# A change to a kernel

A Trainium2 kernel in raw Bass. Each change is traced through the code before it is run; then its result is given, and at the end why.

## The inputs

From the reference program:

~~~python
kernel_name = 'mk_conv_preact_d1_conv_nchw256_r2_d849b3'
_drawn_inputs = setup_inputs
def setup_inputs(seed: int=0):
    np.random.seed(seed)
    _w = jnp.asarray
    def _rec_inputs():
        import jax
        import jax.numpy as jnp
        _gk = jax.random.key(seed)
        x = -0.0002091 + 1 * jax.random.normal(jax.random.fold_in(_gk, 1), (32, 128, 56, 56), jnp.float32)
        return x
    x = _rec_inputs()
    def _L0_conv_setup():
        import jax, jax.numpy as jnp
        import numpy as np
        THRESHOLD = 0.05
        def _quantize(weight, Wp, Wn):
            max_val = jnp.max(jnp.abs(weight))
            safe_max = jnp.where(max_val > 0, max_val, jnp.ones_like(max_val))
            w_norm = jnp.where(max_val > 0, weight / safe_max, weight)
            delta = THRESHOLD * jnp.max(jnp.abs(w_norm))
            tern = jnp.where(w_norm > delta, 1.0, jnp.where(w_norm < -delta, -1.0, 0.0)).astype(weight.dtype)
            wq = jnp.where(tern > 0, Wp[0] * tern, jnp.where(tern < 0, Wn[0] * tern, tern))
            return wq
        key = jax.random.key(seed)
        k1, k2, k3 = jax.random.split(key, 3)
        x = jax.random.normal(k1, (32, 128, 56, 56), dtype=jnp.float32)
        weight = jax.random.normal(k2, (128, 128, 3, 3), dtype=jnp.float32) * 0.05
        bias = jax.random.normal(k3, (128,), dtype=jnp.float32) * 0.01
        Wp = jnp.ones((1,), dtype=jnp.float32)
        Wn = jnp.ones((1,), dtype=jnp.float32)
        return {'x': x, 'weight': weight, 'bias': bias, 'Wp': Wp, 'Wn': Wn}
    _L0_conv_all = _L0_conv_setup()
    _L0_conv_in = {k: v for k, v in _L0_conv_all.items() if k in ('weight', 'bias', 'Wp', 'Wn')}
    del _L0_conv_all
    return {'x': x, 'L0_conv_weight': _L0_conv_in['weight'], 'L0_conv_bias': _L0_conv_in['bias'], 'L0_conv_Wp': _L0_conv_in['Wp'], 'L0_conv_Wn': _L0_conv_in['Wn']}
def setup_inputs(seed=0):
    import zlib
    import numpy as np
    out = dict(_drawn_inputs(seed))
    spreads = {}
    factors = {'L0_conv_bias': 174.019}
    for name, (base, spread) in spreads.items():
        noise = np.random.default_rng([zlib.crc32(name.encode()), seed]).standard_normal(out[name].shape)
        drawn = base * np.exp(spread * noise) if base else spread * noise
        out[name] = jnp.asarray(drawn.astype(out[name].dtype))
    for name, factor in factors.items():
        out[name] = (out[name] * factor).astype(out[name].dtype)
    return out
~~~

## The kernel

This version passes the check below. Parts that the changes do not touch are left out, as marked.

~~~python
from contextlib import ExitStack
import concourse.bass as bass
from concourse import mybir
P = 128
GROUPS = 32
EPS = 1e-5
THRESHOLD = 0.05
NORM_SCALE = 256.0
X_BUFS = 4
# ... lines 10 to 16 stand in the diff
ALU = mybir.AluOpType
ACT = mybir.ActivationFunctionType
F16 = mybir.dt.float16
F32 = mybir.dt.float32
I32 = mybir.dt.int32
AX_X = mybir.AxisListType.X
def conv_preact_kernel(nc, x, weight, bias, wp, wn, out):
    N_IMG, CH, H, W = x.shape
    TAPS = 3
# ... lines 26 to 36 stand in the diff
        def sb(name, shape, dt=F32):
            return ctx.enter_context(nc.sbuf_tensor(name, shape, dt))
# ... lines 39 to 48 stand in the diff
        w_pos = sb("w_pos", [P, P, TAPS, TAPS], F16)
        w_neg = sb("w_neg", [P, P, TAPS, TAPS], F16)
        w_sum = sb("w_sum", [P, TAPS, P], F16)
        w_mid = sb("w_mid", [P, TAPS, P], F16)
        w_comb = sb("w_comb", [P, 4, TAPS, P], F16)
        w_lhsT = sb("w_lhsT", [P, 4, TAPS, P], F16)
        ident = sb("ident", [P, P], F16)
        group_mean = sb("group_mean", [P, P])
        w_absmax = sb("w_absmax", [P, 1])
        w_max = sb("w_max", [P, 1])
        w_consts = sb("w_consts", [P, 8])
        bias_sb = sb("bias_sb", [P, 1])
        wp_sb = sb("wp_sb", [P, 1])
        wn_sb = sb("wn_sb", [P, 1])
        equal = sb("equal", [P, 1])
        differ = sb("differ", [1, 1], I32)
        no_bias = sb("no_bias", [P, 1])
        root_of_zero = sb("root_of_zero", [P, 1])
        out_scale = sb("out_scale", [P, 2, 2])
# ... lines 68 to 87 stand in the diff
        y_stored = [[sem(f"y_stored{b}_{h}") for h in range(HALVES)] for b in range(2)]
        w_loaded = sem("w_loaded")
        scalars_loaded = sem("scalars_loaded")
        consts_step = sem("consts_step")
        consts_ready = sem("consts_ready")
        w_max_local = sem("w_max_local")
        w_max_ready = sem("w_max_ready")
        w_step = sem("w_step")
        flag_ready = sem("flag_ready")
        scale_ready = sem("scale_ready")
        zero_ready = sem("zero_ready")
        w_comb_ready = sem("w_comb_ready")
# ... lines 100 to 109 stand in the diff
        newton_ready = sem("newton_ready")
        scale_of_x_ready = sem("scale_of_x_ready")
        edges_ready = sem("edges_ready")
        plane_ready = [sem(f"plane_ready{j}") for j in range(4)]
        hi_ready = [sem(f"hi_ready{j}") for j in range(4)]
        lo_ready = [sem(f"lo_ready{j}") for j in range(4)]
        product_done = [sem(f"product_done{j}") for j in range(4)]
        c_ready = sem("c_ready")
        d_ready = sem("d_ready")
        even_done = sem("even_done")
        last_residual = sem("last_residual")
        odd_done = sem("odd_done")
        def wait(eng, s, value):
            if not (isinstance(value, int) and value <= 0):
                eng.wait_ge(s, value)
        class Image:
            def __init__(self, q, j):
                self.buf = j % X_BUFS
                self.turn = q + j // X_BUFS
                self.pair = j % 2
                self.q, self.j = q, j
            def count(self, per=1, plus=0):
                return self.q * (per * X_BUFS) + (self.j * per + plus)
            def pair_turns(self, per, plus=0):
                return self.q * (per * X_BUFS // 2) + (self.j // 2 * per + plus)
            def half(self, h, per=1, plus=0):
                return self.count(HALVES * per, h * per + plus)
        def slots(p, eng, emit):
            q0 = p * N_IMG // X_BUFS
            def edge_slot(k):
                emit(*[Image(q0, k + d) if 0 <= k + d < N_IMG else None for d in range(-1, 3)])
            for k in range(-1, 2):
                edge_slot(k)
            with eng.Fori(q0, q0 + N_IMG // X_BUFS - 1) as q:
                for j in range(2, X_BUFS + 2):
                    emit(*[Image(q, j + d) for d in range(-1, 3)])
# ... lines 146 to 161 stand in the diff
            sp.dma_start(w_raw, weight.rearrange("o i h w -> o (i h w)")).then_inc(w_loaded, 16)
            sp.dma_start(bias_sb[:], bias.rearrange("(c a) -> c a", a=1)).then_inc(scalars_loaded, 16)
            sp.dma_start(wp_sb[:], wp.rearrange("(a b) -> a b", a=1).broadcast_to([P, 1])).then_inc(scalars_loaded, 16)
            sp.dma_start(wn_sb[:], wn.rearrange("(a b) -> a b", a=1).broadcast_to([P, 1])).then_inc(scalars_loaded, 16)
            def run(p):
                def half_of(t, h):
                    return t[:, 2 * ROWS * h:2 * ROWS * (h + 1), :].rearrange("p h w -> p (h w)")
                def in_dram(t, img, h):
                    return t[img.count(plus=-p * N_IMG)][:, h * 2 * COLS:(h + 1) * 2 * COLS]
                def residuals(img, plus):
                    return img.pair_turns(16, plus - 16 * p * (img.pair == (N_IMG - 1) % 2))
                def load(img, h):
                    wait(sp, residual_added[img.pair][h], residuals(img, 16 - 16 * (X_BUFS // 2)))
                    sp.dma_start(half_of(x_sb[img.buf], h), in_dram(x_dram, img, h)).then_inc(x_loaded[img.buf], 16)
                def store(img, h, last):
                    if last:
                        sp.wait_ge(even_done, img.half(h, 1, 1))
                        sp.wait_ge(odd_done, img.half(h, 1, 1))
                    else:
                        sp.wait_ge(residual_added[img.pair][h], residuals(img, 16))
                    sp.dma_start(in_dram(out_dram, img, h), half_of(y_sb[img.pair], h)).then_inc(y_stored[img.pair][h], 16)
                def load_first_output(img):
                    for s in plane_ready + [edges_ready, sumsq_ready]:
                        sp.wait_ge(s, img.count(plus=1))
                    for h in range(HALVES):
                        sp.dma_start(half_of(x_sb[img.buf], h), in_dram(out_dram, img, h)).then_inc(prev_loaded[img.buf], 16)
                def emit(prev, now, nxt, far):
# ... lines 189 to 191 left out
                    if far:
                        load(far, 0)
                        load(far, 1)
                    if prev:
                        store(prev, 0, last=not now)
                        store(prev, 1, last=not now)
# ... lines 198 to 200 left out
                for b in range(2):
                    for h in range(HALVES):
# ... lines 203 to 208 left out
        def _(pool):
            nc.gpsimd.memset(group_mean[:], -1.0 / GROUP_N).then_inc(consts_step, 1)
            nc.gpsimd.memset(ident[:], 0.0).then_inc(consts_step, 1)
            pool.wait_ge(consts_step, 2)
            per = P // GROUPS
            g = group_mean[:].rearrange("p (g c) -> p g c", c=per)
            nc.gpsimd.affine_select(out=g, in_=g, compare_op=ALU.is_ge, fill=0.0, base=0,
                                    pattern=[[-per, GROUPS], [0, per]], channel_multiplier=1).then_inc(consts_step, 1)
            nc.gpsimd.affine_select(out=ident[:], in_=ident[:], compare_op=ALU.not_equal, fill=1.0, base=0,
                                    pattern=[[-1, P]], channel_multiplier=1).then_inc(consts_ready, 1)
            pool.wait_ge(consts_step, 3)
            nc.gpsimd.affine_select(out=g, in_=g, compare_op=ALU.is_ge, fill=0.0, base=per - 1,
                                    pattern=[[per, GROUPS], [0, per]], channel_multiplier=-1).then_inc(consts_ready, 1)
# ... lines 222 to 236 stand in the diff
                    if not isinstance(written, int):
                        written, loaded = pool.to_reg(written), pool.to_reg(loaded)
                    pool.wait_ge(consts_ready, 2)
                    pool.wait_ge(even_done, written)
                    pool.wait_ge(odd_done, written)
                    if p:
                        pool.wait_ge(prev_loaded[img.buf], loaded)
# ... lines 244 to 270 stand in the diff
            with pool.If(pool.value_load(differ[0:1, 0:1], min_val=0, max_val=1) != 0):
                run(1)
        @block.scalar
        def _(act):
# ... lines 275 to 322 stand in the diff
                    nc.scalar.activation(junk[:], x_sb[img.buf][:].rearrange("p h w -> p (h w)"), ACT.Square,
                                         bias=negmean[:, b_slice(img)],
# ... lines 325 to 363 stand in the diff
            with act.If(act.value_load(differ[0:1, 0:1], min_val=0, max_val=1) != 0):
                run(1)
        @block.vector
        def _(dve):
            nc.vector.memset(no_bias[:], 0.0).then_inc(zero_ready, 1)
            steps = [0]
            def step(ins):
                steps[0] += 1
                ins.then_inc(w_step, 1)
                dve.wait_ge(w_step, steps[0])
            dve.wait_ge(w_loaded, 16)
            pos = w_pos[:].rearrange("p c h w -> p (c h w)")
            neg = w_neg[:].rearrange("p c h w -> p (c h w)")
            nc.vector.tensor_reduce(w_absmax[:], w_raw, AX_X, ALU.max, apply_absolute_value=True).then_inc(w_max_local, 1)
            dve.wait_ge(scalars_loaded, 48)
            nc.vector.tensor_tensor(differ[:], wp_sb[0:1, :], wn_sb[0:1, :], ALU.not_equal).then_inc(flag_ready, 1)
            nc.vector.tensor_scalar(out_scale[:, 0, 0:1], wp_sb[:], 1.0 / NORM_SCALE, None, ALU.mult)
            nc.vector.tensor_scalar(out_scale[:, 0, 1:2], wp_sb[:], -1.0 / NORM_SCALE, None, ALU.mult)
            nc.vector.tensor_scalar(out_scale[:, 1, 0:1], wn_sb[:], -1.0 / NORM_SCALE, None, ALU.mult)
            nc.vector.tensor_scalar(out_scale[:, 1, 1:2], wn_sb[:], 1.0 / NORM_SCALE, None, ALU.mult).then_inc(scale_ready, 1)
# ... lines 384 to 387 left out
            step(nc.vector.tensor_tensor(col[1], w_max[:], col[0], ALU.add))
            step(nc.vector.reciprocal(col[2], col[1]))
            nc.vector.tensor_scalar(w_raw, w_raw, col[2], None, ALU.mult)
            step(nc.vector.tensor_scalar(col[3], w_max[:], col[2], THRESHOLD, ALU.mult, ALU.mult))
            step(nc.vector.tensor_scalar(col[4], col[3], -1.0, None, ALU.mult))
            step(nc.vector.tensor_scalar(neg, w_raw, col[4], equal[:], ALU.is_lt, ALU.mult))
            step(nc.vector.scalar_tensor_tensor(pos, w_raw, col[3], neg, ALU.is_gt, ALU.subtract))
            nc.vector.tensor_scalar(neg, w_raw, col[4], None, ALU.is_lt)
            def combine(p):
                w = [(w_neg if p else w_pos)[:, :, kh, :].rearrange("p c k -> p k c") for kh in range(TAPS)]
                wait(dve, w_turned, 4 * p)
                step(nc.vector.tensor_tensor(w_sum[:], w[0], w[2], ALU.add))
                step(nc.vector.tensor_scalar(w_sum[:], w_sum[:], 0.5, None, ALU.mult))
# ... lines 401 to 407 stand in the diff
                    for j in js:
# ... lines 409 to 424 stand in the diff
                    dve.wait_ge(std_ready, img.count(plus=1))
                    nc.vector.reciprocal(rstd0[:, b], std[:, b]).then_inc(rstd_ready, 1)
# ... lines 427 to 495 stand in the diff
            with dve.If(dve.value_load(differ[0:1, 0:1], min_val=0, max_val=1) != 0):
                combine(1)
                run(1)
        @block.tensor
        def _(pe):
            def run(p):
                def turn_weights():
                    pe.wait_ge(w_comb_ready, p + 1)
                    for j in range(4):
                        for kw in range(TAPS):
                            ins = nc.tensor.matmul(turned_ps(j)[:, kw * P:(kw + 1) * P], w_comb[:, j, kw, :], ident[:],
                                                   start=True, stop=True)
# ... lines 508 to 580 stand in the diff
            pe.wait_ge(flag_ready, 1)
            with pe.If(pe.value_load(differ[0:1, 0:1], min_val=0, max_val=1) != 0):
                run(1)
_INS = ['x', 'L0_conv_weight', 'L0_conv_bias', 'L0_conv_Wp', 'L0_conv_Wn']
def kernel(**inputs):
    import numpy as _np
    import concourse.bacc as _bacc
    from concourse import mybir as _mybir
    from concourse.bass_utils import run_bass_kernel_spmd as _run
    nc = _bacc.Bacc("TRN2", target_bir_lowering=False, num_devices=1)
    arrays, args = {}, []
    for name in _INS:
# ... lines 593 to 600 left out
~~~

## The check

Each version is built for the chip and then run in the instruction-level simulator with its race detector on. The run must end, and the outputs must be finite and agree with the reference within bounds. A version can fail by a data race, a semaphore race, a deadlock, NaN or inf, wrong values, a read of memory that it has not written, or a refusal by the build. The simulator fills memory that was never written with NaN and refuses most reads of bytes that still belong to an earlier tile.

## Change 1, to the kernel above

~~~diff
--- before.py
+++ after.py
@@ -10,7 +10,8 @@
 HALVES = 2
 C, D, A, B = range(4)
 EVEN, ODD = range(2)
-CUTS = (2, 1, 1, 1)
+BANKS = 4
+VAR_COL, MEAN_COL = 510, 511
 HI, LO = range(2)
 PSUM_BANK = 512
 WARM_UP = 11
@@ -26,11 +27,12 @@
     PAIRS = H // 2
     ROWS = PAIRS // HALVES
     COLS = ROWS * W
-    ROWS0 = PSUM_BANK // W
+    BANK_ROWS = PAIRS // BANKS
+    BANK_COLS = BANK_ROWS * W
     GROUP_N = CH // GROUPS * H * W
     assert CH == P and weight.shape == (P, P, TAPS, TAPS) and PAIRS % HALVES == 0
     assert N_IMG % X_BUFS == 0 and N_IMG >= 2 * X_BUFS
-    assert ROWS0 < ROWS and (ROWS - ROWS0) * W < PSUM_BANK - 2
+    assert PAIRS % BANKS == 0 and BANK_COLS <= VAR_COL and TAPS * P <= PSUM_BANK
     x_dram = x.rearrange("n c h w -> n c (h w)")
     out_dram = out.rearrange("n c h w -> n c (h w)")
     with ExitStack() as ctx:
@@ -39,10 +41,10 @@
         def sem(name):
             return ctx.enter_context(nc.semaphore(name))
         x_sb = [sb(f"x{b}", [P, H, W]) for b in range(X_BUFS)]
-        plane = [[sb(f"plane{b}_{j}", [P, PAIRS, W]) for j in range(4)] for b in range(2)]
+        plane = [sb(f"plane{j}", [P, PAIRS, W]) for j in range(4)]
         parts = sb("parts", [P, 2, 4, 2, PAIRS, W], F16)
-        c_sb = sb("c_sb", [P, HALVES, ROWS, W])
-        d_sb = sb("d_sb", [P, HALVES, ROWS, W])
+        c_sb = sb("c_sb", [P, BANKS, BANK_ROWS, W])
+        d_sb = sb("d_sb", [P, BANKS, BANK_ROWS, W])
         y_sb = [sb(f"y{b}", [P, H, W]) for b in range(2)]
         junk = sb("junk", [P, H * W], F16)
         w_raw = y_sb[1][:].rearrange("p h w -> p (h w)")[:, 0:P * TAPS * TAPS]
@@ -68,20 +70,19 @@
         sums = sb("sums", [P, X_BUFS, 2])
         negmean = sb("negmean", [P, X_BUFS])
         neg2mean = sb("neg2mean", [P, X_BUFS])
-        mean = sb("mean", [P, X_BUFS])
-        var_eps = sb("var_eps", [P, X_BUFS])
+        neg_var = sb("neg_var", [P, X_BUFS])
         std = sb("std", [P, X_BUFS])
         rstd0 = sb("rstd0", [P, X_BUFS])
         newton = sb("newton", [P, X_BUFS])
         norm_scale = sb("norm_scale", [P, X_BUFS])
-        rows_ps = [[ctx.enter_context(nc.psum_tensor(f"{name}_rows{h}", [P, 2 * PSUM_BANK], F32))
-                    for name in ("even", "odd")] for h in range(HALVES)]
-        FIRST_COL = PSUM_BANK - ROWS0 * W
-        var_ps = rows_ps[0][EVEN][:, 2 * PSUM_BANK - 2:2 * PSUM_BANK - 1]
-        mean_ps = rows_ps[0][EVEN][:, 2 * PSUM_BANK - 1:2 * PSUM_BANK]
-        first_mean_ps = rows_ps[1][ODD][:, 2 * PSUM_BANK - 1:2 * PSUM_BANK]
-        def product_ps(h, odd, r0=0, r1=ROWS):
-            return rows_ps[h][odd][:, FIRST_COL + r0 * W:FIRST_COL + r1 * W].rearrange("p (r w) -> p r w", w=W)
+        even_ps = ctx.enter_context(nc.psum_tensor("even_rows", [P, BANKS * PSUM_BANK], F32))
+        odd_ps = ctx.enter_context(nc.psum_tensor("odd_rows", [P, BANKS * PSUM_BANK], F32))
+        STATS_BANK = (BANKS - 1) * PSUM_BANK
+        var_ps = odd_ps[:, STATS_BANK + VAR_COL:STATS_BANK + VAR_COL + 1]
+        mean_ps = odd_ps[:, STATS_BANK + MEAN_COL:STATS_BANK + MEAN_COL + 1]
+        def product_ps(odd, b0=0, b1=BANKS):
+            banks = (odd_ps if odd else even_ps)[:].rearrange("p (b c) -> p b c", c=PSUM_BANK)
+            return banks[:, b0:b1, 0:BANK_COLS].rearrange("p b (r w) -> p b r w", w=W)
         x_loaded = [sem(f"x_loaded{b}") for b in range(X_BUFS)]
         prev_loaded = [sem(f"prev_loaded{b}") for b in range(X_BUFS)]
         residual_added = [[sem(f"residual_added{b}_{h}") for h in range(HALVES)] for b in range(2)]
@@ -100,10 +101,10 @@
         w_turned = sem("w_turned")
         w_ready = sem("w_ready")
         sum_ready = sem("sum_ready")
-        first_mean_summed = sem("first_mean_summed")
+        mean_summed = sem("mean_summed")
         negmean_ready = sem("negmean_ready")
         sumsq_ready = sem("sumsq_ready")
-        summed = sem("summed")
+        var_summed = sem("var_summed")
         var_ready = sem("var_ready")
         std_ready = sem("std_ready")
         rstd_ready = sem("rstd_ready")
@@ -146,16 +147,13 @@
             for k in range(N_IMG - X_BUFS + 2, N_IMG + 1):
                 edge_slot(k)
         def turned_ps(j):
-            return rows_ps[j // 2][j % 2][:, 0:TAPS * P]
+            return even_ps[:, j * PSUM_BANK:j * PSUM_BANK + TAPS * P]
         def b_slice(img):
             return slice(img.buf, img.buf + 1)
-        def piece(t, j, i):
-            n = PAIRS // CUTS[j]
-            return t[:, i * n:(i + 1) * n, :]
         def part(img, j, which):
             return parts[:, img.pair, j, which]
-        def used(img, j):
-            return img.count(CUTS[j], -CUTS[j])
+        def rows_of(t, h, odd):
+            return t[:].rearrange("p (b r o) w -> p b r o w", b=BANKS, o=2)[:, 2 * h:2 * h + 2, :, odd, :]
         block = ctx.enter_context(nc.Block())
         @block.sync
         def _(sp):
@@ -222,15 +220,14 @@
             pool.wait_ge(w_max_local, 1)
             nc.gpsimd.partition_all_reduce(w_max[:], w_absmax[:], P, bass.bass_isa.ReduceOp.max).then_inc(w_max_ready, 1)
             def run(p):
-                def difference(img, j):
+                def difference_b(img, after_c):
                     pool.wait_ge(x_loaded[img.buf], img.turn * 32 + 32)
-                    wait(pool, lo_ready[j], used(img, j))
-                    xs, u = x_sb[img.buf], plane[img.pair][j]
-                    even, odd = xs[:, 0:H:2, :], xs[:, 1:H:2, :]
-                    o, a, b = {D: (u[:], odd, even),
-                               A: (u[:, 1:, :], odd[:, 0:PAIRS - 1, :], odd[:, 1:, :]),
-                               B: (u[:, 0:PAIRS - 1, :], even[:, 0:PAIRS - 1, :], even[:, 1:, :])}[j]
-                    nc.gpsimd.tensor_tensor(o, a, b, ALU.subtract).then_inc(plane_ready[j], 1)
+                    wait(pool, lo_ready[B], img.count())
+                    if after_c:
+                        pool.wait_ge(lo_ready[C], img.count(plus=1))
+                    even = x_sb[img.buf][:, 0:H:2, :]
+                    nc.gpsimd.tensor_tensor(plane[B][:, 0:PAIRS - 1, :], even[:, 0:PAIRS - 1, :], even[:, 1:, :],
+                                            ALU.subtract).then_inc(plane_ready[B], 1)
                 def add_residual(img, h):
                     written = img.half(h, 1, 1)
                     loaded = (img.turn - N_IMG // X_BUFS) * 32 + 32
@@ -244,27 +241,23 @@
                     y, r = (t[:, 2 * ROWS * h:2 * ROWS * (h + 1), :].rearrange("p h w -> p (h w)")
                             for t in (y_sb[img.pair], x_sb[img.buf]))
                     pool.dma_start(y, r, accum_op=ALU.add).then_inc(residual_added[img.pair][h], 16)
-                def add_last_residual(img, h):
+                def add_last_residual(img, odd):
                     if p:
                         pool.wait_ge(prev_loaded[img.buf], (img.turn - N_IMG // X_BUFS) * 32 + 32)
-                    for odd, t, ready in ((1, c_sb, c_ready), (0, d_sb, d_ready)):
-                        pool.wait_ge(ready, img.half(h, 1, 1))
-                        first = 2 * ROWS * h + odd
-                        nc.gpsimd.tensor_tensor(t[:, h], t[:, h], x_sb[img.buf][:, first:first + 2 * ROWS - 1:2, :],
-                                                ALU.add).then_inc(last_residual, 1)
+                    t, ready = ((d_sb, d_ready), (c_sb, c_ready))[odd]
+                    pool.wait_ge(ready, img.count(plus=1))
+                    for h in range(HALVES):
+                        half = t[:, 2 * h:2 * h + 2]
+                        nc.gpsimd.tensor_tensor(half, half, rows_of(x_sb[img.buf], h, odd), ALU.add).then_inc(last_residual, 1)
                 def emit(prev, now, nxt, far):
-                    if now and not nxt:
-                        add_residual(prev, 1)
-                        add_last_residual(now, 0)
-                        add_last_residual(now, 1)
-                    elif prev and now:
-                        add_residual(prev, 1)
                     if nxt:
-                        difference(nxt, D)
-                        difference(nxt, A)
-                        difference(nxt, B)
+                        difference_b(nxt, after_c=now)
                     if now and nxt:
                         add_residual(now, 0)
+                        add_residual(now, 1)
+                    if now and not nxt:
+                        add_last_residual(now, ODD)
+                        add_last_residual(now, EVEN)
                 slots(p, pool, emit)
             run(0)
             pool.wait_ge(flag_ready, 1)
@@ -275,48 +268,45 @@
             act.wait_ge(zero_ready, 1)
             nc.scalar.activation(root_of_zero[:], no_bias[:], ACT.Sqrt)
             def run(p):
-                def copy_c(img, h):
+                def copy_c(img):
                     if p == 0:
                         act.wait_ge(scale_ready, 1)
                         act.wait_ge(scalars_loaded, 48)
-                    act.wait_ge(product_done[C], img.half(h, 1, 1))
-                    wait(act, odd_done, img.half(h, 1, -1))
-                    nc.scalar.activation(c_sb[:, h], product_ps(h, EVEN), ACT.Identity,
-                                         bias=(no_bias if p else bias_sb)[:, 0:1],
+                    act.wait_ge(product_done[C], img.half(HALVES - 1, 1, 1))
+                    wait(act, odd_done, img.half(0))
+                    nc.scalar.activation(c_sb[:], product_ps(EVEN), ACT.Identity, bias=(no_bias if p else bias_sb)[:, 0:1],
                                          scale=out_scale[:, p, 0:1]).then_inc(c_ready, 1)
+                def copy_d(img):
+                    act.wait_ge(product_done[D], img.half(HALVES - 1, 1, 1))
+                    wait(act, even_done, img.half(0))
+                    nc.scalar.activation(d_sb[:], product_ps(ODD), ACT.Identity, bias=(no_bias if p else bias_sb)[:, 0:1],
+                                         scale=out_scale[:, p, 1:2]).then_inc(d_ready, 1)
                 def make_hi(img, j):
                     act.wait_ge(scale_of_x_ready, img.count(plus=1))
                     act.wait_ge(plane_ready[j], img.count(plus=1))
                     if j in (A, B):
                         act.wait_ge(edges_ready, img.count(plus=1))
                     wait(act, product_done[j], img.count(HALVES, -HALVES))
-                    for i in range(CUTS[j]):
-                        nc.scalar.activation(piece(part(img, j, HI), j, i), piece(plane[img.pair][j], j, i), ACT.Copy,
-                                             scale=norm_scale[:, b_slice(img)]).then_inc(hi_ready[j], 1)
+                    nc.scalar.activation(part(img, j, HI), plane[j][:], ACT.Copy,
+                                         scale=norm_scale[:, b_slice(img)]).then_inc(hi_ready[j], 1)
                 def sum_x(img):
                     act.wait_ge(x_loaded[img.buf], img.turn * 32 + 32)
                     wait(act, sumsq_ready, img.count())
                     nc.scalar.activation(junk[:], x_sb[img.buf][:].rearrange("p h w -> p (h w)"), ACT.Copy,
-                                         accum_out=sums[:, (img.buf - 1) % X_BUFS, 1:2]).then_inc(sum_ready, 1)
-                def take_mean(img, first):
-                    if first:
-                        act.wait_ge(first_mean_summed, 2 * p + img.j + 1)
-                    else:
-                        act.wait_ge(summed, img.count())
-                        act.wait_ge(var_ready, img.count())
-                    b, ps = b_slice(img), first_mean_ps if first else mean_ps
-                    nc.scalar.activation(neg2mean[:, b], ps, ACT.Copy, scale=2.0)
-                    nc.scalar.activation(mean[:, b], ps, ACT.Copy, scale=-1.0)
-                    nc.scalar.activation(negmean[:, b], ps, ACT.Copy).then_inc(negmean_ready, 1)
+                                         accum_out=sums[:, img.buf, 1:2]).then_inc(sum_ready, 1)
+                def take_mean(img):
+                    act.wait_ge(mean_summed, img.count(plus=1))
+                    b = b_slice(img)
+                    nc.scalar.activation(neg2mean[:, b], mean_ps, ACT.Copy, scale=2.0)
+                    nc.scalar.activation(negmean[:, b], mean_ps, ACT.Copy).then_inc(negmean_ready, 1)
                 def edges(img):
                     act.wait_ge(negmean_ready, img.count(plus=1))
-                    b = b_slice(img)
                     for j in (A, B):
-                        wait(act, lo_ready[j], used(img, j))
-                    xs, u = x_sb[img.buf], plane[img.pair]
-                    nc.scalar.activation(u[A][:, 0, :], xs[:, 1, :], ACT.Identity, bias=mean[:, b], scale=-1.0)
-                    nc.scalar.activation(u[B][:, PAIRS - 1, :], xs[:, H - 2, :], ACT.Identity,
-                                         bias=negmean[:, b]).then_inc(edges_ready, 1)
+                        wait(act, lo_ready[j], img.count())
+                    xs, bias = x_sb[img.buf], negmean[:, b_slice(img)]
+                    nc.scalar.activation(plane[A][:, 0, :], xs[:, 1, :], ACT.Identity, bias=bias)
+                    nc.scalar.activation(plane[B][:, PAIRS - 1, :], xs[:, H - 2, :], ACT.Identity,
+                                         bias=bias).then_inc(edges_ready, 1)
                 def sum_squares(img):
                     act.wait_ge(negmean_ready, img.count(plus=1))
                     act.wait_ge(sum_ready, img.count(plus=1))
@@ -325,39 +315,43 @@
                                          accum_out=sums[:, img.buf, 0:1]).then_inc(sumsq_ready, 1)
                 def root(img):
                     act.wait_ge(var_ready, img.count(plus=1))
-                    nc.scalar.activation(std[:, b_slice(img)], var_eps[:, b_slice(img)], ACT.Sqrt).then_inc(std_ready, 1)
+                    nc.scalar.activation(std[:, b_slice(img)], neg_var[:, b_slice(img)], ACT.Sqrt,
+                                         scale=-1.0).then_inc(std_ready, 1)
                 def emit(prev, now, nxt, far):
                     first_slot, second_slot = not now and not prev, now and not prev
+                    if first_slot:
+                        sum_x(nxt)
+                        take_mean(nxt)
+                        sum_squares(nxt)
+                        edges(nxt)
+                        sum_x(far)
+                        root(nxt)
+                        make_hi(nxt, C)
+                        make_hi(nxt, D)
                     if now:
                         make_hi(now, A)
-                    if first_slot:
-                        sum_x(nxt)
-                    if now:
                         make_hi(now, B)
-                    if second_slot:
-                        copy_c(now, 0)
-                    if first_slot or second_slot:
-                        take_mean(nxt, True)
-                    if first_slot:
-                        sum_squares(nxt)
-                        edges(nxt)
-                    elif nxt:
-                        edges(nxt)
-                    if now and not second_slot:
-                        copy_c(now, 0)
-                    if now and nxt:
-                        sum_squares(nxt)
-                    if now:
+                        if second_slot:
+                            take_mean(nxt)
+                            sum_squares(nxt)
+                        copy_c(now)
+                        if nxt and not second_slot:
+                            root(nxt)
                         if far:
                             sum_x(far)
-                        copy_c(now, 1)
-                    if nxt:
-                        root(nxt)
-                    if now and far:
-                        take_mean(far, False)
-                    if nxt:
-                        make_hi(nxt, C)
-                        make_hi(nxt, D)
+                        copy_d(now)
+                        if second_slot:
+                            root(nxt)
+                        if nxt:
+                            make_hi(nxt, C)
+                        if far:
+                            take_mean(far)
+                        if nxt:
+                            make_hi(nxt, D)
+                        if far:
+                            sum_squares(far)
+                        if nxt:
+                            edges(nxt)
                 slots(p, act, emit)
             run(0)
             act.wait_ge(flag_ready, 1)
@@ -401,7 +395,7 @@
                 step(nc.vector.tensor_scalar(w_mid[:], w[1], 0.5, None, ALU.mult))
                 nc.vector.tensor_tensor(w_comb[:, C], w_sum[:], w_mid[:], ALU.add)
                 nc.vector.tensor_tensor(w_comb[:, D], w_mid[:], w_sum[:], ALU.subtract)
-                nc.vector.tensor_scalar(w_comb[:, A], w[0], 1.0, None, ALU.mult)
+                nc.vector.tensor_scalar(w_comb[:, A], w[0], -1.0, None, ALU.mult)
                 nc.vector.tensor_scalar(w_comb[:, B], w[2], -1.0, None, ALU.mult).then_inc(w_comb_ready, 1)
             def run(p):
                 def turned_weights(js):
@@ -409,16 +403,31 @@
                         wait(dve, product_done[j], p * N_IMG * HALVES)
                         dve.wait_ge(w_turned, 4 * p + j + 1)
                         nc.vector.tensor_copy(w_lhsT[:, j].rearrange("p k c -> p (k c)"), turned_ps(j)).then_inc(w_ready, 1)
-                def sum_plane(img):
+                def plane_free(img, j):
+                    dve.wait_ge(x_loaded[img.buf], img.turn * 32 + 32)
+                    wait(dve, lo_ready[j], img.count())
+                def make_c(img):
                     dve.wait_ge(negmean_ready, img.count(plus=1))
-                    wait(dve, lo_ready[C], used(img, C))
+                    plane_free(img, C)
                     xs = x_sb[img.buf]
-                    nc.vector.scalar_tensor_tensor(plane[img.pair][C][:], xs[:, 0:H:2, :], neg2mean[:, b_slice(img)],
+                    nc.vector.scalar_tensor_tensor(plane[C][:], xs[:, 0:H:2, :], neg2mean[:, b_slice(img)],
                                                    xs[:, 1:H:2, :], ALU.add, ALU.add).then_inc(plane_ready[C], 1)
-                def variance(img):
-                    dve.wait_ge(summed, img.count(plus=1))
+                def make_d(img):
+                    plane_free(img, D)
+                    xs = x_sb[img.buf]
+                    nc.vector.tensor_tensor(plane[D][:], xs[:, 1:H:2, :], xs[:, 0:H:2, :],
+                                            ALU.subtract).then_inc(plane_ready[D], 1)
+                def make_a(img):
+                    plane_free(img, A)
+                    odd = x_sb[img.buf][:, 1:H:2, :]
+                    nc.vector.tensor_tensor(plane[A][:, 1:, :], odd[:, 1:, :], odd[:, 0:PAIRS - 1, :],
+                                            ALU.subtract).then_inc(plane_ready[A], 1)
+                def variance(img, after_mean=None):
+                    dve.wait_ge(var_summed, img.count(plus=1))
+                    if after_mean:
+                        dve.wait_ge(mean_summed, after_mean.count(plus=1))
                     by = (NORM_SCALE / 2) ** -2
-                    nc.vector.tensor_scalar(var_eps[:, b_slice(img)], var_ps, -by, EPS * by,
+                    nc.vector.tensor_scalar(neg_var[:, b_slice(img)], var_ps, by, -EPS * by,
                                             ALU.mult, ALU.add).then_inc(var_ready, 1)
                 def first_rstd(img):
                     b = b_slice(img)
@@ -427,69 +436,61 @@
                 def newton_factor(img):
                     b = b_slice(img)
                     dve.wait_ge(rstd_ready, img.count(plus=1))
-                    nc.vector.scalar_tensor_tensor(newton[:, b], rstd0[:, b], var_eps[:, b], rstd0[:, b],
-                                                   ALU.mult, ALU.mult).then_inc(newton_ready, 1)
+                    nc.vector.tensor_scalar(newton[:, b], rstd0[:, b], rstd0[:, b], neg_var[:, b],
+                                            ALU.mult, ALU.mult).then_inc(newton_ready, 1)
                 def scale_of_x(img):
                     b = b_slice(img)
                     dve.wait_ge(newton_ready, img.count(plus=1))
-                    nc.vector.scalar_tensor_tensor(norm_scale[:, b], newton[:, b], 3.0, rstd0[:, b], ALU.subtract,
-                                                   ALU.mult, reverse0=True).then_inc(scale_of_x_ready, 1)
+                    nc.vector.tensor_scalar(norm_scale[:, b], newton[:, b], 3.0, rstd0[:, b],
+                                            ALU.add, ALU.mult).then_inc(scale_of_x_ready, 1)
                 def make_lo(img, j):
-                    for i in range(CUTS[j]):
-                        dve.wait_ge(hi_ready[j], img.count(CUTS[j], i + 1))
-                        nc.vector.scalar_tensor_tensor(piece(part(img, j, LO), j, i), piece(plane[img.pair][j], j, i),
-                                                       norm_scale[:, b_slice(img)], piece(part(img, j, HI), j, i),
-                                                       ALU.mult, ALU.subtract).then_inc(lo_ready[j], 1)
-                def y_rows(img, h, odd):
-                    first = 2 * ROWS * h + odd
-                    return y_sb[img.pair][:, first:first + 2 * ROWS - 1:2, :]
-                def sum_second_x(img):
-                    dve.wait_ge(x_loaded[img.buf], img.turn * 32 + 32)
-                    nc.vector.tensor_reduce(sums[:, (img.buf - 1) % X_BUFS, 1:2], x_sb[img.buf][:].rearrange("p h w -> p (h w)"),
-                                            AX_X, ALU.add).then_inc(sum_ready, 1)
-                def copy_d(img, h):
-                    dve.wait_ge(product_done[D], img.half(h, 1, 1))
-                    wait(dve, even_done, img.half(h, 1, -1))
-                    nc.vector.tensor_scalar(d_sb[:, h], product_ps(h, ODD), out_scale[:, p, 1:2],
-                                            (no_bias if p else bias_sb)[:, 0:1], ALU.mult, ALU.add).then_inc(d_ready, 1)
+                    dve.wait_ge(hi_ready[j], img.count(plus=1))
+                    nc.vector.scalar_tensor_tensor(part(img, j, LO), plane[j][:], norm_scale[:, b_slice(img)],
+                                                   part(img, j, HI), ALU.mult, ALU.subtract).then_inc(lo_ready[j], 1)
                 def output_rows(img, h, odd, last=False):
                     prod, other, ready, done = ((A, d_sb, d_ready, even_done), (B, c_sb, c_ready, odd_done))[odd]
                     dve.wait_ge(product_done[prod], img.half(h, 1, 1))
-                    dve.wait_ge(ready, img.half(h, 1, 1))
+                    dve.wait_ge(ready, img.count(plus=1))
                     if last:
-                        dve.wait_ge(last_residual, 2 * HALVES * p + 2 * h + (1 if odd else 2))
+                        dve.wait_ge(last_residual, 2 * HALVES * p + h + (1 if odd else 1 + HALVES))
                     wait(dve, y_stored[img.pair][h], img.pair_turns(16))
-                    nc.vector.scalar_tensor_tensor(y_rows(img, h, odd), product_ps(h, odd), out_scale[:, p, 0:1],
-                                                   other[:, h], ALU.mult, ALU.add).then_inc(done, 1)
+                    nc.vector.scalar_tensor_tensor(rows_of(y_sb[img.pair], h, odd), product_ps(odd, 2 * h, 2 * h + 2),
+                                                   out_scale[:, p, 0:1], other[:, 2 * h:2 * h + 2],
+                                                   ALU.mult, ALU.add).then_inc(done, 1)
                 def emit(prev, now, nxt, far):
-                    first_slot = not now and not prev
-                    if prev:
-                        output_rows(prev, 1, ODD, last=not now)
+                    first_slot, second_slot = not now and not prev, now and not prev
                     if now:
+                        make_lo(now, D)
+                        if nxt and not second_slot:
+                            variance(nxt)
                         make_lo(now, A)
-                        copy_d(now, 0)
+                    if nxt:
+                        make_c(nxt)
+                    if first_slot:
+                        turned_weights((C, D))
+                        variance(nxt)
+                    if nxt:
+                        make_d(nxt)
+                        if not second_slot:
+                            first_rstd(nxt)
+                            newton_factor(nxt)
+                            scale_of_x(nxt)
+                    if first_slot:
+                        turned_weights((A, B))
+                    if now:
                         make_lo(now, B)
-                        output_rows(now, 0, EVEN, last=not nxt)
                     if nxt:
-                        sum_plane(nxt)
-                        if first_slot:
-                            turned_weights((0, 1))
-                        variance(nxt)
-                        first_rstd(nxt)
-                        newton_factor(nxt)
-                        scale_of_x(nxt)
-                        if first_slot:
-                            turned_weights((2, 3))
+                        make_a(nxt)
+                        if second_slot:
+                            variance(nxt, after_mean=far)
+                            first_rstd(nxt)
+                            newton_factor(nxt)
+                            scale_of_x(nxt)
+                        make_lo(nxt, C)
                     if now:
-                        copy_d(now, 1)
-                        output_rows(now, 0, ODD, last=not nxt)
-                    if nxt:
-                        make_lo(nxt, C)
-                        make_lo(nxt, D)
-                    if first_slot:
-                        sum_second_x(far)
-                    if now:
-                        output_rows(now, 1, EVEN, last=not nxt)
+                        for odd in (EVEN, ODD):
+                            for h in range(HALVES):
+                                output_rows(now, h, odd, last=not nxt)
                 slots(p, dve, emit)
             combine(0)
             run(0)
@@ -508,73 +509,80 @@
                         ins.then_inc(w_turned, 1)
                 def warm_up():
                     for _ in range(WARM_UP):
-                        nc.tensor.matmul(rows_ps[1][EVEN][:, PSUM_BANK:PSUM_BANK + TAPS * P], ident[:],
+                        nc.tensor.matmul(odd_ps[:, 0:TAPS * P], ident[:],
                                          w_comb[:, C].rearrange("p k c -> p (k c)"), start=True, stop=True)
-                def sum_first_mean(img):
+                def sum_mean(img, start):
                     pe.wait_ge(sum_ready, img.count(plus=1))
-                    wait(pe, negmean_ready, img.count())
-                    nc.tensor.matmul(first_mean_ps, group_mean[:], sums[:, (img.buf - 1) % X_BUFS, 1:2],
-                                     start=True, stop=True).then_inc(first_mean_summed, 1)
-                def sum_groups(img, after):
+                    nc.tensor.matmul(mean_ps, group_mean[:], sums[:, img.buf, 1:2], start=start, stop=True,
+                                     skip_group_check=not start).then_inc(mean_summed, 1)
+                def sum_var(img, start):
                     pe.wait_ge(sumsq_ready, img.count(plus=1))
-                    wait(pe, var_ready, img.count())
-                    if after:
-                        pe.wait_ge(sum_ready, after.count(plus=1))
-                        pe.wait_ge(negmean_ready, after.count())
-                    n = 2 if after else 1
-                    nc.tensor.matmul(rows_ps[0][EVEN][:, 2 * PSUM_BANK - 2:2 * PSUM_BANK - 2 + n], group_mean[:],
-                                     sums[:, img.buf, 0:n], start=True, stop=True).then_inc(summed, 1)
-                def multiply(img, h, prod):
-                    if h < CUTS[prod]:
-                        pe.wait_ge(lo_ready[prod], img.count(CUTS[prod], h + 1))
-                    if prod in (C, D):
-                        wait(pe, {C: even_done, D: odd_done}[prod], img.half(h, 1, -1))
-                    else:
-                        pe.wait_ge({A: c_ready, B: d_ready}[prod], img.half(h, 1, 1))
+                    nc.tensor.matmul(var_ps, group_mean[:], sums[:, img.buf, 0:1], start=start, stop=True,
+                                     skip_group_check=not start).then_inc(var_summed, 1)
+                def multiply(img, prod, b):
                     odd = prod in (D, B)
                     for kw, which in ((1, HI), (0, HI), (0, LO), (2, HI), (2, LO), (1, LO)):
                         to, of = max(1 - kw, 0), max(kw - 1, 0)
                         n = W - abs(kw - 1)
-                        for r0, r1 in ((0, ROWS0), (ROWS0, ROWS)):
-                            ins = nc.tensor.matmul(product_ps(h, odd, r0, r1)[:, :, to:to + n], w_lhsT[:, prod, kw, :],
-                                                   parts[:, img.pair, prod, which, h * ROWS + r0:h * ROWS + r1, of:of + n],
-                                                   start=(kw, which) == (1, HI) and prod in (C, D),
-                                                   stop=(kw, which) == (1, LO),
-                                                   skip_group_check=prod in (A, B))
-                    ins.then_inc(product_done[prod], 1)
+                        ins = nc.tensor.matmul(product_ps(odd, b, b + 1)[:, 0, :, to:to + n], w_lhsT[:, prod, kw, :],
+                                               part(img, prod, which)[:, b * BANK_ROWS:(b + 1) * BANK_ROWS, of:of + n],
+                                               start=(kw, which) == (1, HI) and prod in (C, D), stop=(kw, which) == (1, LO),
+                                               skip_group_check=prod in (A, B))
+                    if b % 2:
+                        ins.then_inc(product_done[prod], 1)
                 def emit(prev, now, nxt, far):
                     first_slot, second_slot = not now and not prev, now and not prev
                     if first_slot:
                         wait(pe, odd_done, nxt.half(0))
                         wait(pe, even_done, nxt.half(0))
-                        sum_first_mean(nxt)
+                        sum_mean(nxt, start=True)
                         turn_weights()
-                        sum_groups(nxt, None)
+                        pe.wait_ge(negmean_ready, nxt.count(plus=1))
+                        sum_var(nxt, start=True)
                         warm_up()
                     if second_slot:
                         pe.wait_ge(w_ready, 4 * p + 4)
                     if now:
-                        pe.wait_ge(var_ready, now.count(plus=1))
-                        if prev and nxt:
-                            pe.wait_ge(negmean_ready, nxt.count(plus=1))
-                        multiply(now, 0, C)
-                        multiply(now, 0, D)
+                        pe.wait_ge(lo_ready[C], now.count(plus=1))
+                        wait(pe, even_done, now.half(0, 1, -1))
+                        multiply(now, C, 0)
+                        multiply(now, C, 1)
+                        wait(pe, even_done, now.half(0))
+                        multiply(now, C, 2)
+                        multiply(now, C, 3)
+                        wait(pe, odd_done, now.half(0))
                         if second_slot:
-                            sum_first_mean(nxt)
-                        multiply(now, 1, C)
-                        multiply(now, 0, A)
+                            pe.wait_ge(var_ready, now.count(plus=1))
+                            sum_mean(nxt, start=True)
+                        elif nxt:
+                            sum_var(nxt, start=True)
+                        pe.wait_ge(lo_ready[D], now.count(plus=1))
+                        multiply(now, D, 0)
+                        multiply(now, D, 1)
+                        multiply(now, D, 2)
                         if second_slot:
                             pe.wait_ge(negmean_ready, nxt.count(plus=1))
-                        multiply(now, 1, D)
+                        elif nxt:
+                            pe.wait_ge(var_ready, nxt.count(plus=1))
+                        multiply(now, D, 3)
+                        pe.wait_ge(lo_ready[A], now.count(plus=1))
+                        pe.wait_ge(c_ready, now.count(plus=1))
+                        for b in range(BANKS):
+                            multiply(now, A, b)
+                        pe.wait_ge(lo_ready[B], now.count(plus=1))
+                        pe.wait_ge(d_ready, now.count(plus=1))
                         if second_slot:
-                            multiply(now, 0, B)
-                        if nxt:
-                            pe.wait_ge(even_done, now.half(0, 1, 1))
-                            sum_groups(nxt, far)
-                        if not second_slot:
-                            multiply(now, 0, B)
-                        multiply(now, 1, A)
-                        multiply(now, 1, B)
+                            sum_var(nxt, start=False)
+                        if far:
+                            sum_mean(far, start=False)
+                        multiply(now, B, 0)
+                        multiply(now, B, 1)
+                        multiply(now, B, 2)
+                        if second_slot:
+                            pe.wait_ge(var_ready, nxt.count(plus=1))
+                        if far:
+                            pe.wait_ge(negmean_ready, far.count(plus=1))
+                        multiply(now, B, 3)
                 slots(p, pe, emit)
             pe.wait_ge(consts_ready, 2)
             run(0)
~~~

### Trace

1. Hunks in order.
 - Constants: CUTS becomes BANKS=4, with VAR_COL and MEAN_COL 510/511. BANK_ROWS=28/4=7 and BANK_COLS=392.
 - SBUF: `plane` loses double buffering; `c_sb`/`d_sb` become [P,4,7,56]; `neg_var` replaces `mean` and `var_eps`.
 - PSUM: even_ps and odd_ps, four banks each; stats sit in odd bank 3.
 - Semaphores: mean_summed and var_summed.
 - Helpers: turned_ps lands in even banks 0..3; `rows_of` is added.
 - Pool: B only, both residual halves, new last-residual counts.
 - ACT: copy_c and copy_d whole, all sum_x, reordered slots, A edge without sign.
 - DVE: C, D, A planes, new Newton form, w_comb[A] negated.
 - PE: per-bank products, stats with start True or False.

2. Space and shapes. PSUM is 2 x 4 x 2 KiB = 16 KiB, exactly the eight banks. SBUF shrinks by 25088 bytes of planes. A product writes 7 rows x 56 = 392 columns from a bank's start, below 510. `rows_of` gives rows 14b+2r+odd, shape [P,2,7,56], equal to `product_ps(odd, 2h, 2h+2)` and to `other[:, 2h:2h+2]`. Three free dims, and one PSUM input per DVE instruction. Both pointer scalars of newton are fp32.

3. Signs. Plane A is now odd[r]-odd[r-1], its edge x[1]+negmean, and w_comb[A] is multiplied by -1.0: two negations cancel. D stays odd-even and B stays even[r]-even[r+1]. group_mean is negative, so var_ps=-var and neg_var=-(var+eps)*by; Sqrt with scale -1 gets a positive number. newton is about -1, (newton+3)*rstd0 = 2*rstd0 = 256/sqrt(var+eps), since by=128^-2. Values hold.

4. Written bits in odd bank 3. Can `sum_mean(far, start=False)` add onto an old mean? In each slot `multiply(now, D, 3)` comes before it, and its first matmul has start=True. The Trainium skill's PSUM page says this clears the bits of the whole 2 KiB bank on the written quadrants, columns 510 and 511 included, and later writes without the flag overwrite. D3 rewrites all 392 columns, so B3 still accumulates. In slot 0, sum_var(1) and sum_mean(2) use different columns, both clear. The start=True stats matmul precedes D3, when the old image's product is no longer needed: `wait(pe, odd_done, now.half(0))`.

5. Slot -1 (nxt 0, far 1). ACT: sum_x(0) → sum_ready 1; PE sum_mean → mean_summed 1; take_mean → negmean 1; sum_squares → sumsq 1, edges, sum_x(1) → sum_ready 2. PE has turned the weights into even banks 0..3, waits negmean 1, sum_var(0), warms up odd bank 0. DVE: make_c, copies C and D weights, variance(0), make_d. ACT root then unblocks first_rstd, newton and scale. hi C, hi D follow, then make_a and lo C. Nothing waits on a later item. Are turned weights overwritten? Slot 0 waits w_ready 4.

6. Slot 0. PE: C0..3, var_ready 1, sum_mean(1) with sum_ready 2, D0..2. take_mean(1) sits after hi A and hi B of image 0, whose planes and edges exist. negmean 2 releases D3. DVE does lo D, lo A, then make_c(1) on negmean 2. ACT: sum_squares(1), copy_c(0), sum_x(2), copy_d(0), root(1). PE does A, then waits lo B and d_ready, sum_var(1), sum_mean(2) on sum_ready 3. DVE reaches variance(1) after lo B and make_a(1), waiting var_summed 2 and mean_summed 3. var_ready 2 releases root, scale, hi C(1), take_mean(2), then B3. No cycle.

7. Two readers of odd bank 3 at once? The skill says even read against read collides. In slot 0, variance(1) on DVE and take_mean(2) on ACT both become ready at mean_summed 3. ACT has `root(nxt)` ahead, which waits var_ready 2, so variance has finished. PE's write of the mean is ordered by `after_mean=far`. In slot -1 DVE's read follows negmean 1 by way of PE.

8. Middle slot k=10. sum_var(11) needs sumsq 12, done in ACT slot 9. variance(11) is after lo D(10); PE waits var_ready 12 before D3; D0..2 are in other banks. copy_d(10) waits product_done[D]=22, hence after D3 and after variance. sum_mean(12) follows d_ready 11. take_mean(12) reads bank 3 while PE is in B0..2 and DVE in even or odd banks 0,1; `pe.wait_ge(negmean_ready, far...)` guards B3, and the DVE h=1 ODD read waits B3. Even banks: C0,1 wait even_done 2*10-1=19, C2,3 wait 20; A waits c_ready 11. Closed.

9. Single-buffered planes. make_c(11) waits lo_ready[C]>=11, D and A likewise, Pool B and the edges too. Each lo waits its hi, so ACT's reading is also finished. make_a writes rows 1..27 and edges row 0; Pool rows 0..26, edges row 27: disjoint. hi A waits both plane_ready and edges_ready. parts remain paired: hi waits product_done 2*img-2, lo inherits that by hi_ready.

10. c_sb and d_sb. copy_c waits odd_done 2*img, all old readers; copy_d waits even_done 2*img. sums: column 1 of a buffer was read before an earlier take_mean, column 0 before root, both awaited on ACT. junk alternates: sum_x(12) waits sumsq 12, and sum_squares(12) waits sum_ready 13.

11. Pool and SP. difference_b(11) waits lo C(11), which DVE issues before the outputs of 10, so the residual waits after it cannot cycle. Then both halves for image 10. Load of 12 needs only residual 8, complete in Pool slot 8. y stores of image 9 need residual 9, from Pool slot 9.

12. End. k=30: far None, sum_var(31) still runs, residual 30 added. k=31: Pool adds ODD (counts 1,2) on c_ready 32, EVEN (3,4) on d_ready 32. DVE EVEN waits h+3, ODD waits h+1: matching. SP at k=32 waits done counts 64.

13. Removed names (`CUTS`, `piece`, `used`, `mean`, `first_mean_summed`) have no printed user left; the left-out lines cannot be judged. neg2mean carries no increment of its own, but the following negmean instruction on ACT does; ScalarE is strict FIFO.

14. Weighing: no fault was found. The riskiest access is the stat pair in odd bank 3 between D3 and B3, closed by D3's start clearing the bank and by the waits on var_ready and negmean_ready before B3. The remaining doubt is a builder check or an unseen line. The forecast is a pass.

Verdict before the run: it passes the check (chance of passing: 85 in 100).

### Result

The version passed the check. It also gave the right result on a Trainium2 chip.

## Why change 1 passed

A near version failed with a data race:

~~~text
PsumBankConflict: PSUM bank conflict (core 0): DVE READ(odd_rows) and the earlier PE WRITE(odd_rows) both use PSUM bank 7, partitions 0-31, and nothing orders them: the earlier instruction is PE instruction #100 and engine DVE is only synchronized with PE instructions through #99.
Prior Instruction I-2501 :  PE Matmult wait:S[sum_ready]>=3 out=[dt.float32@odd_rows_set+2047:[[2048, 128], [1, 1]]] in=[dt.float32@sums_set+5:[[8, 128], [1, 1]], dt.float32@group_mean_set:[[128, 128], [1, 128]]] start_tensor_calc=False stop_tensor_calc=True tile_size=(128, 128) tile_position=(0, 0)  update:S[mean_summed]++1
[cut]
~~~

From that version to this one:

~~~diff
--- before.py
+++ after.py
@@ -423,6 +423,8 @@
                     nc.vector.tensor_tensor(plane[A][:, 1:, :], odd[:, 1:, :], odd[:, 0:PAIRS - 1, :],
                                             ALU.subtract).then_inc(plane_ready[A], 1)
-                def variance(img):
+                def variance(img, after_mean=None):
                     dve.wait_ge(var_summed, img.count(plus=1))
+                    if after_mean:
+                        dve.wait_ge(mean_summed, after_mean.count(plus=1))
                     by = (NORM_SCALE / 2) ** -2
                     nc.vector.tensor_scalar(neg_var[:, b_slice(img)], var_ps, by, -EPS * by,
@@ -481,5 +483,5 @@
                         make_a(nxt)
                         if second_slot:
-                            variance(nxt)
+                            variance(nxt, after_mean=far)
                             first_rstd(nxt)
                             newton_factor(nxt)
~~~

The easiest place to break is odd bank 3 in slot 0, where both statistics share a bank. PE issues `sum_var(nxt, start=False)` and then `sum_mean(far, start=False)` before B0. DVE's `variance(nxt)` reads `var_ps` from that same bank. Waiting only for `var_summed` 2 orders the read after the first matmul, not after the second one, which writes column 511 (odd_rows offset 3*512+511 = 2047).

The line that keeps it right is `dve.wait_ge(mean_summed, after_mean.count(plus=1))`, reached through `variance(nxt, after_mean=far)`. With far = image 2 it waits for 3, so DVE reads after the mean matmul has completed.

The near version lacks exactly this. Its message names a PE write at `odd_rows_set+2047`, waiting `S[sum_ready]>=3` and raising `mean_summed`, against a DVE read of bank 7, synchronized only one PE instruction short. That is `sum_mean` of image 2 against the read in `variance`.

The rule is in the message and in the PSUM page: two engines on one bank and quadrant collide even at different columns. On the other side, B3 rewrites the bank only after PE waits `var_ready` 2 and `negmean_ready` 3. ACT's `take_mean(far)` comes after `root(nxt)`, which waits `var_ready` 2.

The trace in hindsight. The forecast was right. Step 7 decided it: it names `after_mean=far` as what orders the mean's write before the variance read, and `root(nxt)` as what separates ACT's read.

Step 7 holds as written: "take_mean(2) on ACT both become ready at mean_summed 3" states the semaphore condition, and the step then adds that in ACT's order `root(nxt)` stands ahead of it. Step 12 is loose in one number: at k=32 the SP waits for done counts 63 before storing half 0 and 64 before storing half 1 (`img.half(h, 1, 1)`), not 64 for both.

Step 14 ranks the right bank but credits D3's start and the PE waits before B3, leaving out the DVE wait that the near version proves necessary.

Step 13 rested on left-out lines for the removed names; the pass settles that, and the doubt about a builder check in step 14. The chip result agrees.

To carry over. When two statistics matmuls are written back to back into one PSUM bank and another engine reads only the first, check that the reader also waits for the second, since collisions go by bank and quadrant rather than by column.
